# Row-gather flow control: GPSIMD waits for freed ring slots itself, in place of the per-quad relay on the sync engine

A Trainium2 kernel in raw Bass, reviewed for correctness before it was run.

## The reference

~~~python
import numpy as np
import jax
import jax.numpy as jnp
def _softmax(x, axis=-1):
    return jax.nn.softmax(x, axis=axis)
def _gelu(x):
    return jax.nn.gelu(x, approximate=True)
def _silu(x):
    return jax.nn.silu(x)
def _sigmoid(x):
    return jax.nn.sigmoid(x)
def _layernorm(x, axis=-1, eps=1e-05):
    m = jnp.mean(x, axis=axis, keepdims=True)
    v = jnp.var(x, axis=axis, keepdims=True)
    return (x - m) / jnp.sqrt(v + eps)
def _scatter_add(tgt, idx, src, axis=0):
    return tgt.at[idx].add(src)
def _segment_sum(src, seg, n):
    return jax.ops.segment_sum(src, seg, n)
kernel_name = 'mk_gnn_preln_d2_gnn_r16_8c8140'
def setup_inputs(seed: int=0):
    np.random.seed(seed)
    _w = jnp.asarray
    def _rec_inputs():
        import jax
        import jax.numpy as jnp
        _gk = jax.random.key(seed)
        x = -0.0003713 + 1 * jax.random.normal(jax.random.fold_in(_gk, 1), (6250, 128), jnp.float32)
        src = jax.random.randint(jax.random.fold_in(_gk, 2), (200000,), 0, 6250, jnp.int32)
        dst = jnp.minimum((6250 * jax.random.uniform(jax.random.fold_in(_gk, 3), (200000,)) ** 2.0).astype(jnp.int32), 99999)
        _o = jnp.argsort(dst, stable=True)
        src = src[_o]
        dst = dst[_o]
        edge_attr_16 = 0.000312547 + 1.00004 * jax.random.normal(jax.random.fold_in(_gk, 12), (200000, 16), jnp.float32)
        return (x, src, dst, edge_attr_16)
    x, src, dst, edge_attr_16 = _rec_inputs()
    def _L0_gnn_setup():
        import jax, jax.numpy as jnp
        import numpy as np
        import math
        N = 6250
        E = 62500
        D = 128
        ED = 16
        L = 5
        MID = 3
        ALPHA = 0.2
        THETA = 0.2
        NEG_SLOPE_ATT = 0.2
        def _gat_layer(x, src, dst, ea, W, We, a_src, a_dst, a_edge, b, n):
            h = x @ W
            e = ea @ We
            s = (h @ a_src)[src] + (h @ a_dst)[dst] + e @ a_edge
            s = jax.nn.leaky_relu(s, NEG_SLOPE_ATT)
            smax = jax.ops.segment_max(s, dst, num_segments=n)
            ex = jnp.exp(s - jax.lax.stop_gradient(smax)[dst])
            denom = jax.ops.segment_sum(ex, dst, num_segments=n)
            alpha = ex / denom[dst]
            out = jax.ops.segment_sum(h[src] * alpha[:, None], dst, num_segments=n)
            return out + b
        def _forward(x, edge_index, edge_attr, Ws, Wes, a_srcs, a_dsts, a_edges, biases, mid_ws):
            n = x.shape[0]
            src0, dst0 = (edge_index[0], edge_index[1])
            deg = jax.ops.segment_sum(jnp.ones_like(dst0, dtype=x.dtype), dst0, num_segments=n)
            loop_attr = jax.ops.segment_sum(edge_attr, dst0, num_segments=n) / jnp.clip(deg, 1.0)[:, None]
            loops = jnp.arange(n, dtype=src0.dtype)
            src = jnp.concatenate([src0, loops])
            dst = jnp.concatenate([dst0, loops])
            ea = jnp.concatenate([edge_attr, loop_attr], axis=0)
            x0 = _gat_layer(x, src, dst, ea, Ws[0], Wes[0], a_srcs[0], a_dsts[0], a_edges[0], biases[0], n)
            h = x0
            for i in range(MID):
                c = _gat_layer(h, src, dst, ea, Ws[i + 1], Wes[i + 1], a_srcs[i + 1], a_dsts[i + 1], a_edges[i + 1], biases[i + 1], n)
                beta = math.log(THETA / (i + 1) + 1.0)
                h = (1.0 - ALPHA) * c + ALPHA * x0
                h = (1.0 - beta) * h + beta * (h @ mid_ws[i])
                h = jax.nn.leaky_relu(h, 0.01)
            return _gat_layer(h, src, dst, ea, Ws[L - 1], Wes[L - 1], a_srcs[L - 1], a_dsts[L - 1], a_edges[L - 1], biases[L - 1], n)
        key = jax.random.key(seed)
        ks = jax.random.split(key, 10)
        s = 1.0 / np.sqrt(D)
        se = 1.0 / np.sqrt(ED)
        return {'x': jax.random.normal(ks[0], (N, D), jnp.float32), 'edge_index': jax.random.randint(ks[1], (2, E), 0, N, dtype=jnp.int64), 'edge_attr': jax.random.normal(ks[2], (E, ED), jnp.float32), 'Ws': jax.random.normal(ks[3], (L, D, D), jnp.float32) * s, 'Wes': jax.random.normal(ks[4], (L, ED, D), jnp.float32) * se, 'a_srcs': jax.random.normal(ks[5], (L, D), jnp.float32) * s, 'a_dsts': jax.random.normal(ks[6], (L, D), jnp.float32) * s, 'a_edges': jax.random.normal(ks[7], (L, D), jnp.float32) * s, 'biases': jnp.zeros((L, D), jnp.float32), 'mid_ws': jax.random.normal(ks[8], (MID, D, D), jnp.float32) * s}
    _L0_gnn_all = _L0_gnn_setup()
    _L0_gnn_in = {k: v for k, v in _L0_gnn_all.items() if k in ('Ws', 'Wes', 'a_srcs', 'a_dsts', 'a_edges', 'biases', 'mid_ws')}
    del _L0_gnn_all
    def _L1_gnn_setup():
        import jax, jax.numpy as jnp
        import numpy as np
        N, E, C = (6250, 100000, 128)
        EPS = 1e-05
        def _bn(x, g, b):
            mu = jnp.mean(x, axis=0)
            var = jnp.mean((x - mu) ** 2, axis=0)
            return g * (x - mu) * jax.lax.rsqrt(var + EPS) + b
        key = jax.random.key(seed)
        ks = jax.random.split(key, 8)
        s = 1.0 / np.sqrt(C)
        return {'h': jax.random.normal(ks[0], (N, C), jnp.float32), 'src': jax.random.randint(ks[1], (E,), 0, N, jnp.int32), 'dst': jax.random.randint(ks[2], (E,), 0, N, jnp.int32), 'theta_w': jax.random.normal(ks[3], (C, C), jnp.float32) * s, 'phi_w': jax.random.normal(ks[4], (C, C), jnp.float32) * s, 'fc1_w': jax.random.normal(ks[5], (C, C), jnp.float32) * s, 'bn0_g': jnp.ones((C,), jnp.float32), 'bn0_b': jnp.zeros((C,), jnp.float32), 'bn1_g': jnp.ones((C,), jnp.float32), 'bn1_b': jnp.zeros((C,), jnp.float32)}
    _L1_gnn_all = _L1_gnn_setup()
    _L1_gnn_in = {k: v for k, v in _L1_gnn_all.items() if k in ('theta_w', 'phi_w', 'fc1_w', 'bn0_g', 'bn0_b', 'bn1_g', 'bn1_b')}
    del _L1_gnn_all
    return {'x': x, 'src': src, 'dst': dst, 'edge_attr_16': edge_attr_16, 'L0_gnn_Ws': _L0_gnn_in['Ws'], 'L0_gnn_Wes': _L0_gnn_in['Wes'], 'L0_gnn_a_srcs': _L0_gnn_in['a_srcs'], 'L0_gnn_a_dsts': _L0_gnn_in['a_dsts'], 'L0_gnn_a_edges': _L0_gnn_in['a_edges'], 'L0_gnn_biases': _L0_gnn_in['biases'], 'L0_gnn_mid_ws': _L0_gnn_in['mid_ws'], 'L1_gnn_theta_w': _L1_gnn_in['theta_w'], 'L1_gnn_phi_w': _L1_gnn_in['phi_w'], 'L1_gnn_fc1_w': _L1_gnn_in['fc1_w'], 'L1_gnn_bn0_g': _L1_gnn_in['bn0_g'], 'L1_gnn_bn0_b': _L1_gnn_in['bn0_b'], 'L1_gnn_bn1_g': _L1_gnn_in['bn1_g'], 'L1_gnn_bn1_b': _L1_gnn_in['bn1_b']}
def reference(x, src, dst, edge_attr_16, L0_gnn_Ws, L0_gnn_Wes, L0_gnn_a_srcs, L0_gnn_a_dsts, L0_gnn_a_edges, L0_gnn_biases, L0_gnn_mid_ws, L1_gnn_theta_w, L1_gnn_phi_w, L1_gnn_fc1_w, L1_gnn_bn0_g, L1_gnn_bn0_b, L1_gnn_bn1_g, L1_gnn_bn1_b):
    import jax
    import jax.numpy as jnp
    def _L0_gnn_ref(x, edge_index, edge_attr, Ws, Wes, a_srcs, a_dsts, a_edges, biases, mid_ws):
        import jax, jax.numpy as jnp
        import numpy as np
        import math
        N = 6250
        E = 62500
        D = 128
        ED = 16
        L = 5
        MID = 3
        ALPHA = 0.2
        THETA = 0.2
        NEG_SLOPE_ATT = 0.2
        def _gat_layer(x, src, dst, ea, W, We, a_src, a_dst, a_edge, b, n):
            h = x @ W
            e = ea @ We
            s = (h @ a_src)[src] + (h @ a_dst)[dst] + e @ a_edge
            s = jax.nn.leaky_relu(s, NEG_SLOPE_ATT)
            smax = jax.ops.segment_max(s, dst, num_segments=n)
            ex = jnp.exp(s - jax.lax.stop_gradient(smax)[dst])
            denom = jax.ops.segment_sum(ex, dst, num_segments=n)
            alpha = ex / denom[dst]
            out = jax.ops.segment_sum(h[src] * alpha[:, None], dst, num_segments=n)
            return out + b
        def _forward(x, edge_index, edge_attr, Ws, Wes, a_srcs, a_dsts, a_edges, biases, mid_ws):
            n = x.shape[0]
            src0, dst0 = (edge_index[0], edge_index[1])
            deg = jax.ops.segment_sum(jnp.ones_like(dst0, dtype=x.dtype), dst0, num_segments=n)
            loop_attr = jax.ops.segment_sum(edge_attr, dst0, num_segments=n) / jnp.clip(deg, 1.0)[:, None]
            loops = jnp.arange(n, dtype=src0.dtype)
            src = jnp.concatenate([src0, loops])
            dst = jnp.concatenate([dst0, loops])
            ea = jnp.concatenate([edge_attr, loop_attr], axis=0)
            x0 = _gat_layer(x, src, dst, ea, Ws[0], Wes[0], a_srcs[0], a_dsts[0], a_edges[0], biases[0], n)
            h = x0
            for i in range(MID):
                c = _gat_layer(h, src, dst, ea, Ws[i + 1], Wes[i + 1], a_srcs[i + 1], a_dsts[i + 1], a_edges[i + 1], biases[i + 1], n)
                beta = math.log(THETA / (i + 1) + 1.0)
                h = (1.0 - ALPHA) * c + ALPHA * x0
                h = (1.0 - beta) * h + beta * (h @ mid_ws[i])
                h = jax.nn.leaky_relu(h, 0.01)
            return _gat_layer(h, src, dst, ea, Ws[L - 1], Wes[L - 1], a_srcs[L - 1], a_dsts[L - 1], a_edges[L - 1], biases[L - 1], n)
        return _forward(x, edge_index, edge_attr, Ws, Wes, a_srcs, a_dsts, a_edges, biases, mid_ws)
    def _L1_gnn_ref(h, src, dst, theta_w, phi_w, fc1_w, bn0_g, bn0_b, bn1_g, bn1_b):
        import jax, jax.numpy as jnp
        import numpy as np
        N, E, C = (6250, 100000, 128)
        EPS = 1e-05
        def _bn(x, g, b):
            mu = jnp.mean(x, axis=0)
            var = jnp.mean((x - mu) ** 2, axis=0)
            return g * (x - mu) * jax.lax.rsqrt(var + EPS) + b
        n = h.shape[0]
        x_src = h[src]
        x_dst = h[dst]
        e = (x_dst - x_src) @ theta_w.T + x_src @ phi_w.T
        e = jax.nn.relu(_bn(e, bn0_g, bn0_b))
        e = e @ fc1_w.T
        e = jax.nn.relu(_bn(e, bn1_g, bn1_b))
        agg = jax.ops.segment_sum(e, dst, num_segments=n)
        cnt = jax.ops.segment_sum(jnp.ones((e.shape[0],), e.dtype), dst, num_segments=n)
        x = agg / jnp.maximum(cnt, 1.0)[:, None]
        return jax.nn.relu(x + h)
    edge_index = jnp.stack([src, dst])
    h = jnp.maximum(_layernorm(x, axis=-1), 0.0)
    x = x + _L0_gnn_ref(h, edge_index, edge_attr_16, L0_gnn_Ws, L0_gnn_Wes, L0_gnn_a_srcs, L0_gnn_a_dsts, L0_gnn_a_edges, L0_gnn_biases, L0_gnn_mid_ws)
    h = jnp.maximum(_layernorm(x, axis=-1), 0.0)
    x = x + _L1_gnn_ref(h, src, dst, L1_gnn_theta_w, L1_gnn_phi_w, L1_gnn_fc1_w, L1_gnn_bn0_g, L1_gnn_bn0_b, L1_gnn_bn1_g, L1_gnn_bn1_b)
    return x
_drawn_inputs = setup_inputs
def setup_inputs(seed=0):
    import zlib
    import numpy as np
    out = dict(_drawn_inputs(seed))
    spreads = {'L0_gnn_biases': (0.0, 0.1),
     'L1_gnn_bn0_g': (1.0, 0.2),
     'L1_gnn_bn0_b': (0.0, 0.601),
     'L1_gnn_bn1_g': (1.0, 0.2),
     'L1_gnn_bn1_b': (0.0, 0.281)}
    factors = {'edge_attr_16': 8.0,
     'L0_gnn_Wes': 8.0,
     'L0_gnn_a_srcs': 8.0,
     'L0_gnn_a_dsts': 8.0,
     'L0_gnn_a_edges': 8.0,
     'L0_gnn_mid_ws': 6.345}
    for name, (base, spread) in spreads.items():
        noise = np.random.default_rng([zlib.crc32(name.encode()), seed]).standard_normal(out[name].shape)
        drawn = base * np.exp(spread * noise) if base else spread * noise
        out[name] = jnp.asarray(drawn.astype(out[name].dtype))
    for name, factor in factors.items():
        out[name] = (out[name] * factor).astype(out[name].dtype)
    return out
~~~

## The kernel before

This version passed the check below.

Parts that the change does not touch are left out, as marked.

~~~python
import math
from contextlib import ExitStack
import numpy as np
import concourse.bass as bass
from concourse import mybir
ALU = mybir.AluOpType
ACT = mybir.ActivationFunctionType
AX = mybir.AxisListType
F32 = mybir.dt.float32
BF16 = mybir.dt.bfloat16
I32 = mybir.dt.int32
U32 = mybir.dt.uint32
P = 128
G = 4
GE = G * P
RING = 16
TURN = 2 * RING
UN = 8
AHEAD = 16
BATCH_GROUPS = 4
NO_NODE = 1 << 14
BIG = 2.0 ** 100
NO_MAX = 1e20
ATT_SLOPE, OUT_SLOPE = 0.2, 0.01
ALPHA, THETA = 0.2, 0.2
EPS = 1e-5
# ... lines 27 to 33 left out
def at(i):
    return slice(i, i + 1) if isinstance(i, int) else bass.ds(i, 1)
def span(start, size):
    return slice(start, start + size) if isinstance(start, int) else bass.ds(start, size)
def past(i, n):
    return i >= n if isinstance(i, int) else True
def software_pipeline(eng, n, unroll, stages, begin=None):
    low, high = min(o for o, _ in stages), max(o for o, _ in stages)
    first = -(-(unroll - low) // unroll)
# ... lines 43 to 91 left out
def gnn_kernel(nc, x, src, dst, edge_attr_16, Ws, Wes, a_srcs, a_dsts, a_edges, biases, mid_ws,
               theta_w, phi_w, fc1_w, bn0_g, bn0_b, bn1_g, bn1_b, out):
    N, C = x.shape
    E = src.shape[0]
    ED = edge_attr_16.shape[1]
    L = Ws.shape[0]
    assert C == P and L == 5
    NB = -(-N // P)
    TAIL = N - (NB - 1) * P
    BATCH = 8
    NQ = -(-E // GE)
    LAST = E - (NQ - 1) * GE
    NG = -(-(NQ + NB - 1) // UN) * UN
    NGP = 4
    NR = NGP * P
    PREP = NG - NB + 1
    ROWS = 456
    NBATCH = NG // BATCH_GROUPS
    TILES = BATCH_GROUPS * G
    LOOK, VALUES, TURNED, ADDED = BATCH_GROUPS + 3, BATCH_GROUPS + 1, BATCH_GROUPS + 2, 2
    NTURN = -(-NQ // RING)
    USES = [len(range(k, NQ, RING)) for k in range(RING)]
    HALVES = [len(range(h, NTURN, 2)) for h in range(2)]
    QT = -(-NQ // NGP)
    EP = max(p for p in range(1, P + 1) if E % p == 0)
    ET = E // EP
    CH = 32
    CQ = 8
    NCH = NQ // CQ
    TC = P // ED
    HW = L + 1
# ... lines 123 to 125 left out
    TW = P + 3
    TABLE_PARTS = max(p for p in range(1, 9) if NB % p == 0)
    PB = NB // TABLE_PARTS
    LANE_BITS = 7
    QUAD_BITS = 9
    assert 1 << QUAD_BITS == GE and RING & (RING - 1) == 0
    betas = [math.log(THETA / (i + 1) + 1.0) for i in range(mid_ws.shape[0])]
    src_dram = nc.dram_tensor("sources_by_quad", [NTURN * RING * GE], I32, kind="Internal").ap()
    lane_dram = nc.dram_tensor("ends_by_lane", [E, 2], F32, kind="Internal").ap()
    lane_attr_dram = nc.dram_tensor("attributes_by_lane", [E, ED], F32, kind="Internal").ap()
    sorted_dram = nc.dram_tensor("ends_by_node", [E, 2], F32, kind="Internal").ap()
    sorted_attr_dram = nc.dram_tensor("attributes_by_node", [E, ED], F32, kind="Internal").ap()
    row_dram = nc.dram_tensor("group_table", [NR, 6], I32, kind="Internal").ap()
    done_dram = nc.dram_tensor("groups_done", [NR], I32, kind="Internal").ap()
    base_dram = nc.dram_tensor("group_bases", [NR], F32, kind="Internal").ap()
    fresh_dram = nc.dram_tensor("group_opens_quad", [NR], F32, kind="Internal").ap()
    order_dram = nc.dram_tensor("blocks_by_last_group", [NR], I32, kind="Internal").ap()
    tables = [nc.dram_tensor(f"node_table{i}", [NB * P, TW], F32, kind="Internal").ap() for i in range(2)]
    e0_dram = nc.dram_tensor("edge_features", [P, NQ * GE], F32, kind="Internal").ap()
# ... lines 145 to 147 left out
    with ctx:
        def sb(name, shape, dt=F32):
            return ctx.enter_context(nc.sbuf_tensor(name, shape, dt))
        def sem(name):
            return ctx.enter_context(nc.semaphore(name))
# ... lines 153 to 199 left out
        bank = [ctx.enter_context(nc.psum_tensor(f"bank{i}", [P, 512], F32)) for i in range(8)]
# ... lines 201 to 254 left out
        FLAGS_AT = NGP * GE
        PREV_AT = 2 * ET + 14 * P
# ... lines 257 to 384 left out
        rows_kept = sem("rows_kept")
        waited = {e: sem(f"waited_{e}") for e in ("dve", "pool", "sp", "act", "pe")}
        bn_act = sem("bn_act")
        bn_pe = sem("bn_pe")
# ... lines 389 to 404 left out
        out_stored = sem("out_stored")
        def stand_alone(eng, name):
            eng.sem_inc(waited[name], 1)
        IN_RANGE = "the tables' entries are counts of quads and blocks, clamped where they are made"
        def group_words(eng, r, low, high, waited_against=None):
# ... lines 410 to 412 left out
            return [nc.s_assert_within(w, min_val=0, max_val=n - 1,
                                       skip_runtime_bounds_check_because=None if i == waited_against else IN_RANGE)
                    for i, (w, n) in enumerate(zip(words, (NB, NQ, RING, NB, NB, RING)[low:high]))]
        def order_word(eng, j):
# ... lines 417 to 444 left out
        with nc.Block() as block:
# ... lines 446 to 455 left out
            @block.gpsimd
            def _(pool):
                c = Chain(pool, pool_chain)
                c.link(nc.gpsimd.memset(x0[:, NB - 1, :], 0.0))
# ... lines 460 to 559 left out
        LANDED = 16 * 3
# ... lines 561 to 581 left out
        CHUNKS, KEY_LOADS = ET // CH, 5
        SCATTERS = 32 * CH
        PASS_LINKS = 7 + 3 * P
# ... lines 585 to 609 left out
        def make_slots(dve, n):
            c = Chain(dve, slot_chain, n * PASS_LINKS)
            if n:
                dve.wait_ge(all_scattered, n)
                dve.wait_ge(loaded, 16 * (len(loads) + n * KEY_LOADS))
                c.link(nc.vector.tensor_single_scalar(tmp_i, tmp_i, LANE_BITS, op=ALU.arith_shift_right))
            else:
                c.link(nc.vector.tensor_single_scalar(tmp_i, dst_i, P - 1, op=ALU.bitwise_and))
            c.link(nc.vector.tensor_copy(keys_f, tmp_i))
            with dve.Fori(0, P) as b:
                Chain(dve, slot_count, b + n * P).link(
                    nc.vector.tensor_scalar(out=hit_f, in0=keys_f, scalar1=lane_row[0:EP, at(b)], scalar2=None,
                                            op0=ALU.is_equal, op1=ALU.add, accum_out=bin_count[0:EP, at(b)]))
                stand_alone(dve, "dve")
            dve.wait_ge(slot_counted, n + 1)
            c.link(nc.vector.tensor_copy(bin_total, bank[6][:, P:2 * P]))
# ... lines 626 to 629 left out
            with dve.Fori(0, P) as b:
# ... lines 631 to 633 left out
                c.link(nc.vector.tensor_tensor_scan(run_f, hit_i, hit_i, bin_starts[0:EP, at(b)], ALU.add, ALU.bypass))
                stand_alone(dve, "dve")
                c.link(nc.vector.copy_predicated(slot_f, hit_i, run_f))
                stand_alone(dve, "dve")
            def place(i, k, turn):
                if past(i, 2):
                    dve.wait_ge(scattered[k], SCATTERS * (turn + n * (CHUNKS // 2)))
                    stand_alone(dve, "dve")
                nc.vector.tensor_copy(slot_ring[:, k, :], slot_f[:, span(i * CH, CH)]).then_inc(chunk_made, 1)
            software_pipeline(dve, CHUNKS, 2, [(0, place)])
        def count_slots(pe, n):
            pe.wait_ge(slot_count, (n + 1) * P)
            nc.tensor.matmul(bank[6][:, 0:P], before[0:EP, :], bin_count[0:EP, :], start=True, stop=True)
            nc.tensor.matmul(bank[6][:, P:2 * P], ones[0:EP, :], bin_count[0:EP, :], start=True, stop=True)\
                .then_inc(slot_counted, 1)
        def scatter_all(pool, n):
            _, _, _, ends_to, attributes_to = by_pass[n]
            def scatter(i, k, turn):
                pool.wait_ge(chunk_made, i + (n * CHUNKS + 1))
                pool.wait_ge(chunk_landed[k], LANDED * (turn + (n * (CHUNKS // 2) + 1)))
                stand_alone(pool, "pool")
                for t in range(CH):
                    nc.gpsimd.indirect_dma_start(
                        ends_to, bass.IndirectOffsetOnAxis(ap=slot_ring[:, k, t:t + 1], axis=0),
                        chunk[:, k, t, :], None).then_inc(scattered[k], 16)
                    nc.gpsimd.indirect_dma_start(
                        attributes_to, bass.IndirectOffsetOnAxis(ap=slot_ring[:, k, t:t + 1], axis=0),
                        chunk_attr[:, k, t, :], None).then_inc(scattered[k], 16)
            software_pipeline(pool, CHUNKS, 2, [(0, scatter)])
            for k in range(2):
                pool.wait_ge(scattered[k], SCATTERS * (CHUNKS // 2) * (n + 1))
            pool.sem_inc(all_scattered, 1)
        with nc.Block() as block:
            @block.sync
            def _(sp):
                unordered = sp.value_load(flag[0:1, 0:1], min_val=0, max_val=1)
                with sp.If(unordered == 0):
                    load_quad_dst(sp, dst, False)
# ... lines 672 to 679 left out
            def _(dve):
                unordered = dve.value_load(flag[0:1, 0:1], min_val=0, max_val=1)
                with dve.If(unordered == 1):
                    for n in range(2):
                        make_slots(dve, n)
            @block.tensor
            def _(pe):
                unordered = pe.value_load(flag[0:1, 0:1], min_val=0, max_val=1)
                with pe.If(unordered == 1):
                    for n in range(2):
                        count_slots(pe, n)
            @block.gpsimd
            def _(pool):
                unordered = pool.value_load(flag[0:1, 0:1], min_val=0, max_val=1)
                with pool.If(unordered == 1):
                    for n in range(2):
                        scatter_all(pool, n)
        hp, hp_t, part, own = (node_ring[:, i, :, :] for i in range(4))
        def prepare_rows(block, call, sources, turned, weights, evacuate, table):
# ... lines 699 to 701 left out
            def _(sp):
                to, of = table
                for part_no in range(TABLE_PARTS):
                    blocks = slice(part_no * PB, (part_no + 1) * PB)
                    sp.wait_ge(rows_copied, n0 + (part_no + 1) * PB)
                    stand_alone(sp, "sp")
                    sp.dma_start(to[:, blocks, :], of[:, blocks, :]).then_inc(table_stored, 16)
                sp.wait_ge(table_stored, 16 * TABLE_PARTS * (call + 1))
                stand_alone(sp, "sp")
            @block.vector
            def _(dve):
                software_pipeline(dve, NB, 2, sources(dve))
            @block.tensor
            def _(pe):
# ... lines 716 to 720 left out
                def project(i, k, turn):
# ... lines 722 to 724 left out
                    nc.tensor.matmul(bank[4 + k][:, 0:width], hp_t[:, k, :], weights, start=True, stop=True)\
                        .then_inc(rows_made, 1)
                software_pipeline(pe, NB, 2, [(0, turn_rows), (-1, project)])
            @block.scalar
            def _(act):
# ... lines 730 to 734 left out
                def copy_rows(i, k, turn):
                    act.wait_ge(rows_made, n0 + i + 1)
                    evacuate(i, bank[4 + k][:, 0:width]).then_inc(rows_copied, 1)
                software_pipeline(act, NB, 2, [(0, copy_turned), (-1, copy_rows)])
        LN_LINKS = 8
        def normalise(block, call, rows_in):
# ... lines 741 to 749 left out
                c.link(nc.vector.tensor_add(ln_mv[:, :, 0], mean_e, mean_o))
                c.link(nc.vector.tensor_sub(half_gap, mean_e, mean_o))
                c.link(nc.vector.tensor_scalar(out=ln_mv[:, :, 0], in0=ln_mv[:, :, 0], scalar1=0.5, scalar2=None,
                                               op0=ALU.mult))
                c.link(nc.vector.tensor_mul(half_gap, half_gap, half_gap))
                c.link(nc.vector.tensor_add(sq_e, sq_e, sq_o))
                c.link(nc.vector.scalar_tensor_tensor(out=sq_e, in0=half_gap, scalar=C / 4.0, in1=sq_e,
                                                      op0=ALU.mult, op1=ALU.add))
                dve.wait_ge(ln_act, call + 1)
                c.link(nc.vector.reciprocal(ln_mv[:, :, 1], ln_stat[:, :, 3]))
                c.link(nc.vector.tensor_mul(ln_mv[:, :, 1], ln_mv[:, :, 1], real_rows[:, :]))
            @block.scalar
            def _(act):
                act.wait_ge(ln_chain, call * LN_LINKS + 6)
                nc.scalar.activation(ln_stat[:, :, 3], ln_stat[:, :, 2], ACT.Sqrt, bias=eps_col[:, :], scale=1.0 / C)\
                    .then_inc(ln_act, 1)
        def block_of(t, b):
            return t[:, at(b), :].rearrange("p a c -> p (a c)")
        def rows_of(t, b):
            return t[:, at(b), 1:P + 1].rearrange("p a c -> p (a c)")
        def norm_rows(call):
            def sources(dve):
                def make(i, k, turn):
                    if past(i, 2):
                        dve.wait_ge(src_transposed, call * NB + i - 1)
                    nc.vector.tensor_scalar(out=hp[:, k, :], in0=block_of(x0, i), scalar1=ln_mv[:, at(i), 0],
                                            scalar2=ln_mv[:, at(i), 1], op0=ALU.subtract, op1=ALU.mult)\
                        .then_inc(src_made, 1)
                return [(0, make)]
            return sources
        def relu_turned(to, of):
            return nc.scalar.activation(to, of, ACT.Relu)
        def biased_turned(to, of):
            return nc.scalar.activation(to, of, ACT.Identity, bias=bias_cols[:, 0:1])
        def to_hx(i, product):
            return nc.scalar.activation(hx[:, at(i), 1:TW].rearrange("p a c -> p (a c)"), product, ACT.Copy)
        def to_acc(i, product):
            return nc.scalar.activation(acc[:, at(i), 1:TW].rearrange("p a c -> p (a c)"), product, ACT.Copy)
        hx_table = (tab_blocks[0], hx)
        acc_table = (tab_blocks[1][:, :, 1:TW], acc[:, :, 1:TW])
        def load_first_turns(sp):
            for half in range(2):
                sp.dma_start(idx[:, half, :, :], idx_turns[half], allow_slow_non_contiguous=True).then_inc(idx_landed[half], 16)
        def open_stream(sp):
            load_first_turns(sp)
            sp.sem_inc(slots_open, RING)
        def stream_rows(block, layer):
            q0 = layer * NQ
            @block.sync
            def _(sp):
                def load_idx(i, k, turn):
                    if k % RING == 0 and past(i, TURN):
                        half = k // RING
                        sp.dma_start(idx[:, half, :, :], idx_turns[at(turn * 2 + half)].rearrange("t p s q -> (t p) s q"),
                                     allow_slow_non_contiguous=True)\
                            .then_inc(idx_landed[half], 16)
                def relay(i, k, turn):
                    s = k % RING
                    sp.wait_ge(rows_landed[s], 16 * G * (layer * USES[s] + turn * 2 + (k // RING + 1)))
                    sp.sem_inc(quads_ready, 1)
                def open_slot(i, k, turn):
                    if past(i, RING):
                        groups = sp.value_load(done_of[0:1, at(i - RING)], min_val=1, max_val=NG)
                        sp.wait_ge(slot_free, groups + layer * NG)
                        sp.sem_inc(slots_open, 1)
                software_pipeline(sp, NQ, TURN, [(12, load_idx), (0, relay), (6, open_slot)])
                if 1 <= layer < L:
                    load_first_turns(sp)
                    sp.wait_ge(slot_free, (layer + 1) * NG)
                    sp.sem_inc(slots_open, RING)
                if layer == L - 1:
                    sp.dma_start(fresh_of, fresh_dram.rearrange("(a g) -> a g", a=1)[:, 0:NG].broadcast_to([P, NG]))\
                        .then_inc(fresh_landed, 16)
                    for part_no in range(TABLE_PARTS):
                        blocks_of = slice(part_no * PB, (part_no + 1) * PB)
                        sp.wait_ge(v_scaled, part_no + 1)
                        sp.dma_start(tab_blocks[L % 2][:, blocks_of, 1:P + 1], acc[:, blocks_of, 1:P + 1])\
                            .then_inc(table_stored, 16)
            @block.gpsimd
            def _(pool):
                if layer == L:
                    pool.wait_ge(table_stored, 16 * TABLE_PARTS * 3)
                elif layer > 1:
                    pool.wait_ge(rows_stored, 16 * NB * (layer - 1))
                def gather(i, k, turn):
                    half, s = k // RING, k % RING
                    if s == 0:
                        pool.wait_ge(idx_landed[half], 16 * (layer * HALVES[half] + turn + 1))
                    pool.wait_ge(slots_open, q0 + i + 1)
                    stand_alone(pool, "pool")
                    for q in range(G):
                        nc.gpsimd.indirect_dma_start(
                            rows[:, s, q * TW:(q + 1) * TW], None, tables[layer % 2],
                            bass.IndirectOffsetOnAxis(ap=idx[:, half, s, q:q + 1].bitcast(U32), axis=0))\
                            .then_inc(rows_landed[s], 16)
                software_pipeline(pool, NQ, TURN, [(0, gather)])
        def words_of(slot, word):
            return rows[:, at(slot), :].rearrange("p a (q w) -> p (a q) w", w=TW)[:, :, word]
        def quad_dst(quad):
            return dst_of[:, at(quad), :].rearrange("p a (q b) -> p (a q) b", b=1).broadcast_to([P, G, P])
        def base_of(i):
            return group_base[:, at(i)]
        lanes_by_tile = lane_row[:, :].rearrange("p (a c) -> p a c", a=1).broadcast_to([P, G, P])
        START_LINKS = 9
        TILE_LINKS, CARRY_LINKS, SHIFT_LINKS = 4, 8, 11
        SCAN_LINKS = TILE_LINKS + CARRY_LINKS + SHIFT_LINKS
        WEIGHTS_AT = TILE_LINKS + CARRY_LINKS + 6
        NORM_LINKS = 3
        def attend(block, layer):
            g0 = layer * NG
            q0 = layer * NQ
            b0 = layer * NBATCH
            first, last = layer == 0, layer == L - 1
            state = hx if first else acc
            room = first_scratch if first else scratch
            n0, m0 = (layer + 1) * NB, (layer - 1) * NB
            start0 = layer * START_LINKS
            PIECES = 8 if first else 3
            stream_rows(block, layer)
            def again(i, n):
                return not first or past(i, n)
            def groups(*stages):
                return [(offset, stage, 0, NG) for offset, stage in stages]
            def blocks(*stages):
                return [(offset, stage, PREP, PREP + NB) for offset, stage in stages]
            def place_of(k):
                return (k // BATCH_GROUPS) % 2, (k % BATCH_GROUPS) * G
            turned_bank = [bank[r][:, 0:GE // 2].bitcast(BF16) for r in range(2)]
            turned_logit, turned_keep = bank[2][0:TILES, P:2 * P], bank[2][0:TILES, 2 * P:3 * P]
            spread_ends = bank[2][0:TILES, 3 * P:3 * P + 4 * TILES]
            turned_top = bank[2][:, 0:TILES]
            values = [bank[r][:, 0:TILES * 6] for r in (3, 7)]
            tail, head, inner, begins = (room.ends[:, i, :] for i in range(4))
            carry, back = room.carried[:, 0, :], room.carried[:, 1, :]
            @block.vector
            def _(dve):
                c = Chain(dve, start_chain, start0)
                logit, pair, rest = small[:, 2, :], small[:, 3:5, :], small[:, 5:7, :]
                if first:
# ... lines 889 to 892 left out
                    c.link(nc.vector.memset(acc[:, :, :], 0.0))
                else:
                    dve.wait_ge(rows_copied, n0)
                    c.link(nc.vector.tensor_add(logit, acc[:, :, P + 1], acc[:, :, P + 2]))
# ... lines 897 to 901 left out
                if not first:
# ... lines 903 to 905 left out
                    nc.vector.memset(acc[:, :, 0], 1.0)
                else:
                    dve.sem_inc(start_chain, 2)
                    c.n += 2
                pieces = room.block_values.rearrange("p b (a w) -> p w a b", w=3)
# ... lines 911 to 913 left out
                c.link(nc.vector.tensor_sub(pieces[:, 2], rest, pieces[:, 1]))
                stand_alone(dve, "dve")
                now = {}
                def step_words(s):
                    return group_words(dve, s + LOOK, 1, 4, waited_against=0)
                def fetch(s):
                    if isinstance(s, int) and s + LOOK >= ROWS:
                        return
                    now["quad"], now["slot"], now["late_block"] = now.pop("next", None) or step_words(s)
                    if last and isinstance(s, int) and s == PREP:
                        dve.wait_ge(x_landed, 64)
                        bias_blocks = bias_last[:, :].rearrange("p (a c) -> p a c", a=1).broadcast_to([P, NB, P])
                        nc.vector.tensor_add(x0[:, :, :], x0[:, :, :], bias_blocks).then_inc(last_bias, 1)
                        dve.wait_ge(last_bias, 1)
                def make_mask(i, k, b):
                    if again(i, AHEAD):
                        dve.wait_ge(slot_free, g0 + i - (AHEAD - 1))
                    nc.vector.scalar_tensor_tensor(out=mask[:, k, :].rearrange("p (q c) -> p q c", c=P),
                                                   in0=lanes_by_tile, scalar=base_of(i), in1=quad_dst(now["quad"]),
# ... lines 933 to 935 left out
                def add_terms(i, k, b):
                    quad, slot = now["quad"], now["slot"]
                    r, t = place_of(k)
                    dve.wait_ge(quads_ready, quad + (q0 + 1))
                    of_edges = terms[:, at(quad), :, layer:HW:L - layer].rearrange("p a q w -> p (a q) w")
                    nc.vector.tensor_add(room.edge[:, r, t:t + G, :],
                                         rows[:, at(slot), :].rearrange("p a (q w) -> p (a q) w", w=TW)[:, :, P + 1:P + 3],
                                         of_edges).then_inc(edges_made, 1)
                def top_by_tile(i, k, b):
# ... lines 945 to 948 left out
                    c.link(nc.vector.tensor_copy(room.keep[:, 0:P], turned_keep))
                    nc.vector.tensor_reduce(room.inner, room.keep[:, 1:P], AX.X, ALU.min)
                    c.link(nc.vector.tensor_tensor_scan(room.ahead, room.keep[:, 0:P], turned_logit, -BIG,
                                                        ALU.min, ALU.max))
                    c.link(nc.vector.tensor_tensor_scan(room.back, room.keep[:, P:0:-1], room.ahead[:, ::-1], -BIG,
                                                        ALU.min, ALU.max))
                    c.link(nc.vector.tensor_copy(carry[:, 0:1], carry[:, TILES:TILES + 1]))
                def top_by_batch(i, k, b):
# ... lines 957 to 960 left out
                    c.link(nc.vector.tensor_copy(room.ends.rearrange("p a t -> p (a t)"), spread_ends))
                    nc.vector.tensor_tensor(out=room.through, in0=inner, in1=begins, op=ALU.min)
                    c.link(nc.vector.tensor_tensor(out=room.through_back[:, 0:TILES - 1], in0=inner[:, 0:TILES - 1],
                                                   in1=begins[:, 1:TILES], op=ALU.min))
                    nc.vector.tensor_tensor_scan(carry[:, 1:TILES + 1], room.through, tail, carry[:, 0:1],
                                                 ALU.min, ALU.max)
                    c.link(nc.vector.tensor_tensor_scan(room.back_row, room.through_back[:, ::-1], head[:, ::-1], -BIG,
                                                        ALU.min, ALU.max))
                    c.link(nc.vector.tensor_tensor(out=back[:, 0:TILES - 1], in0=room.back_row[:, TILES - 2::-1],
                                                   in1=begins[:, 1:TILES], op=ALU.min))
                    own_tile = ident[0:TILES, 0:TILES].rearrange("p (a t) -> p a t", a=1).broadcast_to([TILES, 2, TILES])
                    c.link(nc.vector.tensor_mul(room.own, room.carried[:, :, 0:TILES], own_tile))
                    c.link(nc.vector.reduce_sum(room.into, room.own, AX.X))
                    c.link(nc.vector.tensor_tensor_scan(room.ahead, room.keep[:, 0:P], turned_logit, room.into[:, 0:1],
                                                        ALU.min, ALU.max))
                    c.link(nc.vector.tensor_tensor_scan(room.tile_top[:, ::-1], room.keep[:, P:0:-1],
                                                        room.ahead[:, ::-1], room.into[:, 1:2], ALU.min, ALU.max))
                def shift_edges(i, k, b):
                    if k % BATCH_GROUPS:
# ... lines 980 to 984 left out
                    edge_logit, top_logit = room.logit[:, 0, :], room.logit[:, 1, :]
                    n = 2 if first else 1
                    dve.wait_ge(values_spread, g0 + i + BATCH_GROUPS)
                    dve.wait_ge(tops_turned, b0 + b + 1)
# ... lines 989 to 992 left out
                    c.link(nc.vector.scalar_tensor_tensor(out=room.begun, in0=carry[0:1, 0:1], scalar=edge[0:1, 0, 1:2],
                                                          in1=dst_value[0:1, 0:1], op0=ALU.min, op1=ALU.add))
                    nc.vector.memset(edge[0:1, 0, 1:2], -BIG)
                    nc.vector.scalar_tensor_tensor(out=room.logit, in0=room.logit, scalar=ATT_SLOPE, in1=room.logit,
# ... lines 997 to 1008 left out
                    c.link(nc.vector.scalar_tensor_tensor(out=room.change[:, 0, :], in0=edge[:, :, 1], scalar=0.0,
                                                          in1=room.fall, op0=ALU.min, op1=ALU.max))
                    pieces = room.parts[:, r, :, :].rearrange("p t w -> p w t")
                    piece = [pieces[:, w:w + 3 * n - 2:3] for w in range(3)]
# ... lines 1013 to 1017 left out
                def add_change(i, k, b):
                    changed = bank[4 + (k + 1) % 2][:, 3 * P:]
                    if again(i, 1):
                        dve.wait_ge(slot_free, g0 + i)
                    dve.wait_ge(change_summed, g0 + i + 1)
                    if first:
# ... lines 1024 to 1029 left out
                def accumulate(i, k, b):
                    late = now["late_block"]
                    dve.wait_ge(rescale_made, g0 + i + 1)
                    dve.wait_ge(slot_free, g0 + i + 1)
                    dve.wait_ge(change_summed, g0 + (min(i + 2, NG) if isinstance(i, int) else i + 2))
                    if again(i, 1):
                        dve.wait_ge(acc_added, (2 if first else 1) * i if first else NG * (layer + 1) + i)
                    of_block = acc[:, at(late), 0:P + 1].rearrange("p a c -> p (a c)")
                    if first:
# ... lines 1039 to 1051 left out
                def invert_weight(i, k, b):
                    now["whole_block"] = order_word(dve, i - PREP)
                    dve.wait_ge(acc_added, NG * (layer + 1) + i)
                    stand_alone(dve, "dve")
                    nc.vector.reciprocal(share[:, k % 2, :], acc[:, at(now["whole_block"]), 0]).then_inc(share_made, 1)
# ... lines 1057 to 1123 left out
            def _(pe):
# ... lines 1125 to 1176 left out
                def sum_change(i, k, b):
# ... lines 1178 to 1182 left out
                    elif not first:
                        pe.wait_ge(acc_added, NG * (layer + 1) + i - 2)
                    if again(i, 2):
                        pe.wait_ge(change_added, g0 + i - 1)
# ... lines 1187 to 1190 left out
                def weigh(i, k, b):
# ... lines 1192 to 1198 left out
                    elif not first:
                        pe.wait_ge(acc_added, NG * (layer + 1) + i - 1)
                    if again(i, 1):
                        pe.wait_ge(change_added, g0 + i)
# ... lines 1203 to 1207 left out
                    for q in range(G):
                        ins = nc.tensor.matmul(bank[4 + r][:, 0:P + 1], room.weighted[:, r, q * P:(q + 1) * P],
                                               rows[:, at(slot), q * TW:q * TW + P + 1].rearrange("p a w -> p (a w)"),
                                               start=(q == 0), stop=(q == G - 1))
                    ins.then_inc(slot_free, 1)
                turned_at, mixed_at, product_at = bank[6][:, 0:P], bank[6][:, P:2 * P], bank[6][:, 2 * P:4 * P]
                def turn_rows(i, k, b):
# ... lines 1215 to 1227 left out
                def project(i, k, b):
                    j = i - PREP
                    pe.wait_ge(src_copied, n0 + (min(j + 2, NB) if isinstance(i, int) else j + 2))
                    pe.wait_ge(rows_copied, n0 + j)
                    if last:
# ... lines 1233 to 1249 left out
            def _(act):
# ... lines 1251 to 1256 left out
                def weigh_mask(i, k, b):
# ... lines 1258 to 1260 left out
                    if again(i, 2):
                        act.wait_ge(slot_free, g0 + i - 1)
                    for q in range(G):
                        ins = nc.scalar.activation(room.weighted[:, k % 2, q * P:(q + 1) * P], mask[:, k, q * P:(q + 1) * P],
# ... lines 1265 to 1276 left out
                def hot_lanes(i, k, b):
                    if past(i, 2):
                        act.wait_ge(slot_free, g0 + i - 1)
                    nc.scalar.activation(hot[:, k % 2, :], mask[:, k, :], ACT.Copy).then_inc(lanes_hot, 1)
                def copy_turned(i, k, b):
# ... lines 1282 to 1367 left out
        FIRST_LOADS, COUNT_AT, CHUNK_LOADS = 8, 32, 40
        START_BANKS = (4, 5, 7, 0)
        N_CHUNKS = NCH + 1
# ... lines 1371 to 1376 left out
        with nc.Block() as block:
# ... lines 1378 to 1386 left out
            def _(sp):
# ... lines 1388 to 1397 left out
                sp.dma_start(group_rows[:, :, :], row_dram[0:ROWS, :].rearrange("(a g) w -> a g w", a=1))\
                    .then_inc(tables_loaded, 16)
                sp.dma_start(done_of[:, :], done_dram[0:NQ].rearrange("(a g) -> a g", a=1)).then_inc(tables_loaded, 16)
                sp.dma_start(group_base[:, :], base_dram.rearrange("(a g) -> a g", a=1)[:, 0:NG].broadcast_to([P, NG]))\
                    .then_inc(tables_loaded, 16)
# ... lines 1403 to 1409 left out
            @block.gpsimd
            def _(pool):
                pool.wait_ge(table_stored, 16 * TABLE_PARTS)
            @block.tensor
            def _(pe):
# ... lines 1415 to 1431 left out
                def turn_attributes(i, k, turn):
                    r = k % 2
                    pe.wait_ge(attr_landed[k], 16 * (turn + 1) + (32 if i == NCH else 0) if isinstance(i, int)
                               else 16 * (turn + 1))
                    if past(i, 2):
# ... lines 1437 to 1575 left out
        MERGE_LINKS = 9
# ... lines 1577 to 1603 left out
        def scale_sums(block, layer):
            @block.gpsimd
            def _(pool):
                def scale(i, k, turn):
                    if past(i, 2):
                        pool.wait_ge(own_made, layer * NB + i - 1)
                        stand_alone(pool, "pool")
                    nc.gpsimd.tensor_mul(part[:, k, :], rows_of(acc, i), from_acc[:, at(i)].broadcast_to([P, P]))\
# ... lines 1612 to 1652 left out
        with nc.Block() as block:
# ... lines 1654 to 1657 left out
            def _(act):
# ... lines 1659 to 1666 left out
                def place_rows(i, k, turn):
                    act.wait_ge(quads_ready, now["quad"] + (q0 + 1))
                    if past(i, 4):
                        act.wait_ge(feat_summed, i - 3)
# ... lines 1671 to 1673 left out
                    nc.scalar.activation(rows_st[:, k % 4, :].rearrange("p (q c) -> p q c", q=G),
                                         rows[:, at(now["slot"]), :].rearrange("p a (q w) -> p (a q) w", w=TW)[:, :, 1:P + 1],
                                         ACT.Identity, scale=fresh_of[:, at(i)]).then_inc(slot_free, 1)
                def place_u(i, k, turn):
                    if past(i, 2):
# ... lines 1679 to 1682 left out
                def store(i, k, turn):
# ... lines 1684 to 1687 left out
                    stand_alone(act, "act")
                    act.dma_start(e0_dram[:, span(quad * GE, GE)], feat[:, k % 4, :]).then_inc(feat_stored, 16)
                software_pipeline(act, NG, UN, [(2, place_rows), (0, place_u), (-2, store)], fetch)
                act.wait_ge(feat_stored, 16 * NG)
            @block.tensor
            def _(pe):
                def spread_lanes(i, k, turn):
                    r = k % 2
                    pe.wait_ge(slot_free, g0 + i + 1)
                    if past(i, 2):
                        pe.wait_ge(hot_made, i - 1)
# ... lines 1699 to 1754 left out
        FILL = NQ * GE / E
# ... lines 1756 to 1786 left out
        with nc.Block() as block:
            @block.sync
            def _(sp):
                def load(i, k, turn):
                    if past(i, 8):
                        sp.wait_ge(relu_made, i - 7)
                    sp.dma_start(feat_in[:, k, :], e0_dram[:, span(i * GE, GE)]).then_inc(feat_landed[k], 16)
                software_pipeline(sp, NQ, BATCH, [(0, load)])
            @block.scalar
# ... lines 1796 to 1823 left out
        EMPTY = (NQ * GE - E) / E
# ... lines 1825 to 1864 left out
        with nc.Block() as block:
            @block.gpsimd
            def _(pool):
                software_pipeline(pool, NG, BATCH, [(0, hots(nc.gpsimd, pool, "pool", range(2, G), c_hot_late))])
            @block.sync
            def _(sp):
                def load(i, k, turn):
                    quad = group_word(sp, i, 1, NQ)
                    if past(i, 8):
                        sp.wait_ge(c_relu, i - 7)
                    sp.dma_start(feat_in[:, k, :], e0_dram[:, span(quad * GE, GE)]).then_inc(feat_landed[k], 16)
                software_pipeline(sp, NG, BATCH, [(0, load)])
            @block.scalar
# ... lines 1878 to 1971 left out
_INS = ['x', 'src', 'dst', 'edge_attr_16', 'L0_gnn_Ws', 'L0_gnn_Wes', 'L0_gnn_a_srcs', 'L0_gnn_a_dsts',
        'L0_gnn_a_edges', 'L0_gnn_biases', 'L0_gnn_mid_ws', 'L1_gnn_theta_w', 'L1_gnn_phi_w', 'L1_gnn_fc1_w',
        'L1_gnn_bn0_g', 'L1_gnn_bn0_b', 'L1_gnn_bn1_g', 'L1_gnn_bn1_b']
def kernel(**inputs):
# ... lines 1976 to 1979 left out
    for name in _INS:
        a = np.ascontiguousarray(inputs[name])
        arrays[f"in_{name}"] = a
        args.append(nc.dram_tensor(f"in_{name}", a.shape, mybir.dt.from_np(a.dtype), kind="ExternalInput").ap())
    shape = tuple(inputs['x'].shape)
    out = nc.dram_tensor("out", shape, F32, kind="ExternalOutput").ap()
# ... lines 1986 to 1989 left out
~~~

## The change

The sync engine used to read each quad's "groups done" count, wait for `slot_free`, and then open one ring slot for the gather queue. The change moves that wait onto GPSIMD, which loads the counts four at a time and waits on `slot_free` directly. `slots_open` now only announces that a whole layer may start, one increment per layer. The aim is to take a semaphore hop and a register load per quad off the sync engine, so that gathers start as soon as a slot is free.

~~~diff
--- before.py
+++ after.py
@@ -791,9 +791,9 @@
             for half in range(2):
                 sp.dma_start(idx[:, half, :, :], idx_turns[half], allow_slow_non_contiguous=True).then_inc(idx_landed[half], 16)
         def open_stream(sp):
             load_first_turns(sp)
-            sp.sem_inc(slots_open, RING)
+            sp.sem_inc(slots_open, 1)
         def stream_rows(block, layer):
             q0 = layer * NQ
             @block.sync
             def _(sp):
@@ -806,18 +806,13 @@
                 def relay(i, k, turn):
                     s = k % RING
                     sp.wait_ge(rows_landed[s], 16 * G * (layer * USES[s] + turn * 2 + (k // RING + 1)))
                     sp.sem_inc(quads_ready, 1)
-                def open_slot(i, k, turn):
-                    if past(i, RING):
-                        groups = sp.value_load(done_of[0:1, at(i - RING)], min_val=1, max_val=NG)
-                        sp.wait_ge(slot_free, groups + layer * NG)
-                        sp.sem_inc(slots_open, 1)
-                software_pipeline(sp, NQ, TURN, [(12, load_idx), (0, relay), (6, open_slot)])
+                software_pipeline(sp, NQ, TURN, [(12, load_idx), (0, relay)])
                 if 1 <= layer < L:
                     load_first_turns(sp)
                     sp.wait_ge(slot_free, (layer + 1) * NG)
-                    sp.sem_inc(slots_open, RING)
+                    sp.sem_inc(slots_open, 1)
                 if layer == L - 1:
                     sp.dma_start(fresh_of, fresh_dram.rearrange("(a g) -> a g", a=1)[:, 0:NG].broadcast_to([P, NG]))\
                         .then_inc(fresh_landed, 16)
                     for part_no in range(TABLE_PARTS):
@@ -830,14 +825,23 @@
                 if layer == L:
                     pool.wait_ge(table_stored, 16 * TABLE_PARTS * 3)
                 elif layer > 1:
                     pool.wait_ge(rows_stored, 16 * NB * (layer - 1))
+                now = {}
                 def gather(i, k, turn):
                     half, s = k // RING, k % RING
                     if s == 0:
                         pool.wait_ge(idx_landed[half], 16 * (layer * HALVES[half] + turn + 1))
-                    pool.wait_ge(slots_open, q0 + i + 1)
-                    stand_alone(pool, "pool")
+                    if isinstance(i, int) and i == 0:
+                        pool.wait_ge(slots_open, layer + 1)
+                        stand_alone(pool, "pool")
+                    if past(i, RING):
+                        if k % G == 0:
+                            _, now["done"] = nc.values_load_multi_w_load_instructions(
+                                done_of[0:1, span(i - RING, min(G, NQ - i) if isinstance(i, int) else G)],
+                                engines=(pool.engine,), min_val=1, max_val=NG)
+                        pool.wait_ge(slot_free, now["done"][k % G] + layer * NG)
+                        stand_alone(pool, "pool")
                     for q in range(G):
                         nc.gpsimd.indirect_dma_start(
                             rows[:, s, q * TW:(q + 1) * TW], None, tables[layer % 2],
                             bass.IndirectOffsetOnAxis(ap=idx[:, half, s, q:q + 1].bitcast(U32), axis=0))\
~~~

## The check

The check is the build for the chip, then a run in the instruction-level simulator with its race detector on. The run must end, and the outputs must be finite and agree with the reference within bounds. The ways it can end:

A. it passes
B. a data race: two accesses to the same memory (SBUF, PSUM or DRAM) that nothing orders, a PSUM bank conflict among them
C. a semaphore race: a wait that different increments can meet, or an increment or clear that is not ordered with a wait and can change what the wait sees
D. deadlock or hang: instructions wait on each other for ever, whether the build finds the cycle, the simulator stops, or the run times out
E. NaN or inf turns up in an output or on the way
F. wrong values: finite, but they differ from the reference by more than the check allows
G. a read of memory that was never written or still holds another tile's data, or an access out of bounds
H. the build refuses the kernel: no space, an operand or instruction that the hardware rules do not allow, or a check of the builder such as low-precision accumulation
I. the chip stops the program with an error

## The review, before the run

**Sizes.** E = 200000 and GE = 512 give NQ = 391, NB = 49 and NG = 440. RING is 16 and TURN is 32. The Pool pipeline has one stage. It should run quads 0–31 unrolled, 11 looped turns over quads 32–383, and an unrolled tail 384–390.

**`slots_open` counts.** The old total per layer was RING + (NQ − RING) = NQ, against waits of `q0 + i + 1`. Layer 0's end opens nothing (`if 1 <= layer < L`), so `open_stream` must already have run once for layer 0 and once for layer 1. The new increments are therefore 2 from `open_stream` and 4 from layers 1–4. The waits are `layer + 1` for layers 0–5, which needs 6. They match. Each increment follows the landing of all the previous layer's gathers, so it cannot race with an earlier wait.

**First 16 quads of a layer.** Only i = 0 waits, and Pool issues in order. SP increments after `sp.wait_ge(slot_free, (layer + 1) * NG)`, so every reader of the ring has finished.

**Reuse of `rows` slots, i >= 16.** `pool.wait_ge(slot_free, now["done"][k % G] + layer * NG)` uses the same table word and base that SP used. In attention, PE's last `weigh` matmul increments `slot_free`; in layer L, ACT's `place_rows` does. Both follow the other readers of that quad through the existing chains.

**Write after write, and `rows_landed[s]`.** Pool no longer inherits SP's knowledge directly. It still has a path: SP waits for `rows_landed[s]`, increments `quads_ready`, and DVE's `add_terms` waits for `quad + (q0 + 1)`. That chain leads to `weigh`, `slot_free` and Pool. In layer L, ACT waits on `quads_ready` itself. Increments for the next use of a slot thus stay behind SP's previous wait.

**`idx` halves.** `load_idx(i)` runs at SP step i − 12, after `relay(i - 13)`. The half's last user is quad i − 17, already landed. Removing the offset-6 stage leaves the low and high offsets at 0 and 12.

**Deadlock.** Gather i needs indices that depend on quads up to i − 13, and groups that finish quad i − 16. Lookahead is `LOOK` = 7 groups, whose quads span less than the ring. The old coupling to `relay(i - 6)` is gone, so the constraints are looser. At most 16 quads are in flight, which the start of a layer already allowed.

**Batch of four counts.** The reload happens at `k % G == 0`. The first reload is at i = 16, the loop body reloads at k = 0, and the tail starts at 384, again k = 0. No value crosses from the loop into the tail. At i = 388 the span is `min(4, 3)` = 3, covering `done_of` 372–374. In the loop the largest start is 380 − 16 = 364, so the slice ends at 368, below 391.

**Registers and build rules.** Four counts are live at once, and the loads name the Pool engine. Pool already performs register loads (`flag`) and register-valued waits (`turn`). The bounds 1..NG match the old load.

**Numerics.** Indices, tables and arithmetic are untouched.

**Least trusted place.** `done_of` is now read by Pool, while its DMA signals `tables_loaded`, whose wait is not shown. SP read the table in layer 0 with no wait inside `stream_rows`, so SP must wait earlier. Other blocks read `flag` on several engines at entry with no wait, which implies that a block's end orders engines. Pool is then ordered too, unless layer 0 shares the loading block and `open_stream` precedes that wait. A hidden extra waiter on `slots_open` would hang, but nothing shown suggests one.

Chances: A 80%, B 6%, C 3%, D 5%, E 0.5%, F 1%, G 1.5%, H 2.5%, I 0.5%.

Forecast: A

## The result

The version read memory that it had not written, or went out of bounds.

~~~text
RuntimeError: Attempt to read data for sbuf tensor done_of (id: 36) accessed memory that's uninitialized
~~~

## The repair

A later version passed the same check. Against the failing version:

~~~diff
--- before.py
+++ after.py
@@ -828,18 +828,20 @@
                     pool.wait_ge(rows_stored, 16 * NB * (layer - 1))
                 now = {}
                 def gather(i, k, turn):
                     half, s = k // RING, k % RING
                     if s == 0:
                         pool.wait_ge(idx_landed[half], 16 * (layer * HALVES[half] + turn + 1))
                     if isinstance(i, int) and i == 0:
                         pool.wait_ge(slots_open, layer + 1)
                         stand_alone(pool, "pool")
+                    if layer == 0 and isinstance(i, int) and i == RING:
+                        pool.wait_ge(tables_loaded, 48)
                     if past(i, RING):
                         if k % G == 0:
                             _, now["done"] = nc.values_load_multi_w_load_instructions(
                                 done_of[0:1, span(i - RING, min(G, NQ - i) if isinstance(i, int) else G)],
                                 engines=(pool.engine,), min_val=1, max_val=NG)
                         pool.wait_ge(slot_free, now["done"][k % G] + layer * NG)
                         stand_alone(pool, "pool")
                     for q in range(G):
                         nc.gpsimd.indirect_dma_start(
~~~

## Why

**The fault.** Pool's new load of `done_of` has nothing that orders it behind the DMA that fills `done_of`.

SP issues the writer: `sp.dma_start(done_of[:, :], done_dram[0:NQ].rearrange("(a g) -> a g", a=1)).then_inc(tables_loaded, 16)`. It stands between the loads of `group_rows` and `group_base`, which increment the same semaphore.

The new reader on Pool is the `nc.values_load_multi_w_load_instructions(` call over `done_of[0:1, span(i - RING, ...)]`. It is guarded by `past(i, RING)` and `k % G == 0`. In a layer's first turn it therefore runs first at i = 16 and reads entries 0 to 3.

**What Pool has waited for by then in layer 0:**
- `idx_landed[0]` and `idx_landed[1]`, for the gather indices;
- `slots_open >= 1`, which `open_stream` gives;
- `table_stored`, in the short Pool body of the block that loads `done_of`.

No printed Pool line waits on `tables_loaded`. So Pool can issue the 16 gathers of quads 0 to 15 and load from `done_of` before that DMA has landed. The simulator then reports that `done_of` "accessed memory that's uninitialized".

**Why the old version passed.** In the printed code only SP read `done_of`, in `open_slot`. Pool's gather 16 needed `slots_open >= 17`. SP added the seventeenth count only after its own `value_load` of the table and its wait on `slot_free`. The table's arrival thus stood before gather 16, and Pool needed only the semaphore. The change took away that hop and gave Pool the read, but no wait for the data. SP's own wait for the table is not printed; it must be among the lines left out, since the old version passed.

**Other readings.** An overrun does not fit. The slice that reaches furthest is entries 372 to 374 at i = 388, and the DMA fills all of `done_of[:, :]` from 391 entries. The bytes can be unwritten only before the DMA lands.

**The repair.** One statement is added: `if layer == 0 and isinstance(i, int) and i == RING:` with `pool.wait_ge(tables_loaded, 48)`. It stands just before the first load.

The three visible loads give 3 × 16 = 48. Waiting for 32 because `done_of` is issued second would not do. The Trainium skill's "DMA: Bandwidth & Descriptors" says that when DMAs in flight share a semaphore, an intermediate value does not tell which of them has landed.

The test needs i to be a Python integer. With low = 0, `first` comes to 1, so the first turn of 32 quads appears to be unrolled and i = 16 qualifies. One wait serves later layers too, since Pool's wait stands earlier in its own program and no other write to `done_of` is printed. The first 16 gathers still start early, because they do not read the table.

This cures the fault: the read now follows the write. Nothing else in the code changed, so the `slots_open` counts, the batches of four and the `slot_free` waits stand as they were.

**Not settled.** The message names no engine, layer or trip. Pool, layer 0 and i = 16 come from the code and from where the repair stands. The place of `open_stream`'s call and the exact block that holds layer 0's gathers are left out. Whether left-out lines also increment `tables_loaded` is not shown either.

## On a chip

It could do harm there: if the load ran before the DMA landed, Pool would take stale SBUF bytes as a count of groups, so a value too small would let a gather overwrite ring rows still in use, and one too large would hold Pool longer than needed or for ever. This rests on the code and on the Trainium skill's "Trainium Architecture — The Big Picture", by which engines are independent and are ordered only through semaphores. Whether the DMA would land before Pool reaches that load on a chip is not shown.

## The review in hindsight

The review found the very place and then dismissed it. Under "Least trusted place" it wrote that `done_of` "is now read by Pool, while its DMA signals `tables_loaded`, whose wait is not shown". It went on that "a block's end orders engines. Pool is then ordered too, unless layer 0 shares the loading block and `open_stream` precedes that wait." It assumed the exception away and gave G 1.5%.

Two printed pieces spoke for the exception. The block whose SP body loads `done_of` also has a Pool body with the single line `pool.wait_ge(table_stored, 16 * TABLE_PARTS)`. And `stream_rows` has no wait on `table_stored` or `rows_stored` for layer 0. That lone line is the natural guard for layer 0's gathers, which suggests that they share the block of the table load. The block structure itself is left out, so this was a strong hint rather than proof.

The second gap is in the `slots_open` section, which checked the counts and that no increment races with an earlier wait. From gather 16 of layer 0 on, the old semaphore carried at least two facts to Pool: the slot was free, and the table had landed, since SP added those counts after its own `value_load`. Asking what each old increment stood behind would have shown the second fact lost. The review did rightly note that SP "must wait earlier", but that wait belongs to SP and by itself orders nothing on Pool.

## What to carry to other kernels

When a read moves from one engine to another, look for a wait on the new engine for the DMA that fills the data, or for an increment that stands behind such a wait and that the new engine waits for; the old engine's wait does not by itself come with it. When a semaphore hop is removed, list everything its increment stood behind, not only the counts. Where several DMAs in flight together share one semaphore, wait for the full sum of their increments before reading any of their targets.
